# Ordering of work units that share the single auxiliary PSUM bank, with retuned lags and buffer counts in the attention pipeline

A Trainium2 kernel in Tile, reviewed for correctness before it was run.

## The reference

~~~python
import numpy as np
import jax
import jax.numpy as jnp
def _softmax(x, axis=-1):
    return jax.nn.softmax(x, axis=axis)
def _gelu(x):
    return jax.nn.gelu(x, approximate=True)
def _silu(x):
    return jax.nn.silu(x)
def _sigmoid(x):
    return jax.nn.sigmoid(x)
def _layernorm(x, axis=-1, eps=1e-05):
    m = jnp.mean(x, axis=axis, keepdims=True)
    v = jnp.var(x, axis=axis, keepdims=True)
    return (x - m) / jnp.sqrt(v + eps)
def _scatter_add(tgt, idx, src, axis=0):
    return tgt.at[idx].add(src)
def _segment_sum(src, seg, n):
    return jax.ops.segment_sum(src, seg, n)
kernel_name = 'mk_seq_postln_d1_jaxref_r4_085bc8'
def setup_inputs(seed: int=0):
    np.random.seed(seed)
    _w = jnp.asarray
    def _L0_attn_setup():
        import jax, jax.numpy as jnp
        import numpy as np
        D_MODEL = 256
        NUM_HEADS = 16
        D_HEAD = D_MODEL // NUM_HEADS
        LN_EPS = 1e-05
        def apply_rope(x):
            L = x.shape[2]
            inv_freq = 1.0 / 10000.0 ** (jnp.arange(0, D_HEAD, 2, dtype=jnp.float32) / D_HEAD)
            freqs = jnp.arange(L, dtype=jnp.float32)[:, None] * inv_freq[None, :]
            sin = jnp.sin(freqs)[None, None]
            cos = jnp.cos(freqs)[None, None]
            x1 = x[..., ::2]
            x2 = x[..., 1::2]
            rot = jnp.stack([x1 * cos - x2 * sin, x1 * sin + x2 * cos], axis=-1)
            return rot.reshape(x.shape)
        key = jax.random.key(seed)
        ks = jax.random.split(key, 10)
        B, L = (4, 512)
        s = 1.0 / np.sqrt(D_MODEL)
        inp = {'x': jax.random.normal(ks[0], (B, L, D_MODEL), dtype=jnp.float32), 'ln_gamma': jnp.ones((D_MODEL,), jnp.float32), 'ln_beta': jnp.zeros((D_MODEL,), jnp.float32), 'Wq': jax.random.normal(ks[1], (D_MODEL, D_MODEL), jnp.float32) * s, 'bq': jnp.zeros((D_MODEL,), jnp.float32), 'Wk': jax.random.normal(ks[2], (D_MODEL, D_MODEL), jnp.float32) * s, 'bk': jnp.zeros((D_MODEL,), jnp.float32), 'Wv': jax.random.normal(ks[3], (D_MODEL, D_MODEL), jnp.float32) * s, 'bv': jnp.zeros((D_MODEL,), jnp.float32), 'Wo': jax.random.normal(ks[4], (D_MODEL, D_MODEL), jnp.float32) * s, 'bo': jnp.zeros((D_MODEL,), jnp.float32)}
        return inp
    _L0_attn_in = _L0_attn_setup()
    def _L0_ffn_setup():
        import jax, jax.numpy as jnp
        import numpy as np
        DIM = 256
        def _reference_tuple_inner(x, W_r, W_k, W_v, mu_r, mu_k):
            B, T, C = x.shape
            x_prev = jnp.concatenate([jnp.zeros((B, 1, C), x.dtype), x[:, :-1, :]], axis=1)
            xr = mu_r * x + (1.0 - mu_r) * x_prev
            xk = mu_k * x + (1.0 - mu_k) * x_prev
            r = jax.nn.sigmoid(jnp.einsum('btc,dc->btd', xr, W_r))
            k = jnp.einsum('btc,dc->btd', xk, W_k)
            k_act = jnp.square(jax.nn.relu(k))
            out = r * jnp.einsum('btc,dc->btd', k_act, W_v)
            new_state = x[:, -1, :]
            return (out, new_state)
        key = jax.random.key(seed)
        ks = jax.random.split(key, 6)
        B, T, C = (8, 512, DIM)
        x = jax.random.normal(ks[0], (B, T, C), dtype=jnp.float32)
        s = 1.0 / np.sqrt(C)
        W_r = jax.random.uniform(ks[1], (C, C), jnp.float32, -s, s)
        W_k = jax.random.uniform(ks[2], (C, C), jnp.float32, -s, s)
        W_v = jax.random.uniform(ks[3], (C, C), jnp.float32, -s, s)
        mu_r = jax.random.uniform(ks[4], (C,), jnp.float32)
        mu_k = jax.random.uniform(ks[5], (C,), jnp.float32)
        return {'x': x, 'W_r': W_r, 'W_k': W_k, 'W_v': W_v, 'mu_r': mu_r, 'mu_k': mu_k}
    _L0_ffn_in = _L0_ffn_setup()
    _d = {'L0_attn_x': _L0_attn_in['x'], 'L0_attn_ln_gamma': _L0_attn_in['ln_gamma'], 'L0_attn_ln_beta': _L0_attn_in['ln_beta'], 'L0_attn_Wq': _L0_attn_in['Wq'], 'L0_attn_bq': _L0_attn_in['bq'], 'L0_attn_Wk': _L0_attn_in['Wk'], 'L0_attn_bk': _L0_attn_in['bk'], 'L0_attn_Wv': _L0_attn_in['Wv'], 'L0_attn_bv': _L0_attn_in['bv'], 'L0_attn_Wo': _L0_attn_in['Wo'], 'L0_attn_bo': _L0_attn_in['bo'], 'L0_ffn_W_r': _L0_ffn_in['W_r'], 'L0_ffn_W_k': _L0_ffn_in['W_k'], 'L0_ffn_W_v': _L0_ffn_in['W_v'], 'L0_ffn_mu_r': _L0_ffn_in['mu_r'], 'L0_ffn_mu_k': _L0_ffn_in['mu_k']}
    _x0 = _d['L0_attn_x']
    _d['L0_attn_x'] = jax.random.normal(jax.random.fold_in(jax.random.key(seed), 1), (8, 1024, 256), dtype=_x0.dtype)
    del _x0
    return _d
def reference(L0_attn_x, L0_attn_ln_gamma, L0_attn_ln_beta, L0_attn_Wq, L0_attn_bq, L0_attn_Wk, L0_attn_bk, L0_attn_Wv, L0_attn_bv, L0_attn_Wo, L0_attn_bo, L0_ffn_W_r, L0_ffn_W_k, L0_ffn_W_v, L0_ffn_mu_r, L0_ffn_mu_k):
    def _L0_attn_ref(x, ln_gamma, ln_beta, Wq, bq, Wk, bk, Wv, bv, Wo, bo):
        import jax, jax.numpy as jnp
        import numpy as np
        D_MODEL = 256
        NUM_HEADS = 16
        D_HEAD = D_MODEL // NUM_HEADS
        LN_EPS = 1e-05
        def apply_rope(x):
            L = x.shape[2]
            inv_freq = 1.0 / 10000.0 ** (jnp.arange(0, D_HEAD, 2, dtype=jnp.float32) / D_HEAD)
            freqs = jnp.arange(L, dtype=jnp.float32)[:, None] * inv_freq[None, :]
            sin = jnp.sin(freqs)[None, None]
            cos = jnp.cos(freqs)[None, None]
            x1 = x[..., ::2]
            x2 = x[..., 1::2]
            rot = jnp.stack([x1 * cos - x2 * sin, x1 * sin + x2 * cos], axis=-1)
            return rot.reshape(x.shape)
        B, L, _ = x.shape
        mu = jnp.mean(x, axis=-1, keepdims=True)
        var = jnp.mean(jnp.square(x - mu), axis=-1, keepdims=True)
        xn = (x - mu) * jax.lax.rsqrt(var + LN_EPS) * ln_gamma + ln_beta
        def heads(t):
            return t.reshape(B, L, NUM_HEADS, D_HEAD).transpose(0, 2, 1, 3)
        q = heads(xn @ Wq + bq)
        k = heads(xn @ Wk + bk)
        v = heads(xn @ Wv + bv)
        q = apply_rope(q)
        k = apply_rope(k)
        scores = jnp.einsum('bhid,bhjd->bhij', q, k) / jnp.sqrt(jnp.float32(D_HEAD))
        mask = jnp.tril(jnp.ones((L, L), jnp.float32))[None, None]
        scores = scores * mask + (1.0 - mask) * -1000000000.0
        probs = jax.nn.softmax(scores, axis=-1)
        out = jnp.einsum('bhij,bhjd->bhid', probs, v)
        out = out.transpose(0, 2, 1, 3).reshape(B, L, D_MODEL)
        out = out @ Wo + bo
        return x + out
    def _L0_ffn_ref(x, W_r, W_k, W_v, mu_r, mu_k):
        import jax, jax.numpy as jnp
        import numpy as np
        DIM = 256
        def _reference_tuple_inner(x, W_r, W_k, W_v, mu_r, mu_k):
            B, T, C = x.shape
            x_prev = jnp.concatenate([jnp.zeros((B, 1, C), x.dtype), x[:, :-1, :]], axis=1)
            xr = mu_r * x + (1.0 - mu_r) * x_prev
            xk = mu_k * x + (1.0 - mu_k) * x_prev
            r = jax.nn.sigmoid(jnp.einsum('btc,dc->btd', xr, W_r))
            k = jnp.einsum('btc,dc->btd', xk, W_k)
            k_act = jnp.square(jax.nn.relu(k))
            out = r * jnp.einsum('btc,dc->btd', k_act, W_v)
            new_state = x[:, -1, :]
            return (out, new_state)
        return _reference_tuple_inner(x, W_r, W_k, W_v, mu_r, mu_k)[0]
    x = L0_attn_x
    x = _layernorm(x + _L0_attn_ref(x, L0_attn_ln_gamma, L0_attn_ln_beta, L0_attn_Wq, L0_attn_bq, L0_attn_Wk, L0_attn_bk, L0_attn_Wv, L0_attn_bv, L0_attn_Wo, L0_attn_bo), axis=-1)
    x = _layernorm(x + _L0_ffn_ref(x, L0_ffn_W_r, L0_ffn_W_k, L0_ffn_W_v, L0_ffn_mu_r, L0_ffn_mu_k), axis=-1)
    return x
_drawn_inputs = setup_inputs
def setup_inputs(seed=0):
    import zlib
    import numpy as np
    out = dict(_drawn_inputs(seed))
    spreads = {'L0_attn_ln_gamma': (1.0, 0.6),
     'L0_attn_ln_beta': (0.0, 0.1),
     'L0_attn_bq': (0.0, 0.8),
     'L0_attn_bk': (0.0, 0.8),
     'L0_attn_bv': (0.0, 0.1),
     'L0_attn_bo': (0.0, 0.1)}
    factors = {'L0_ffn_W_r': 3.149, 'L0_ffn_mu_r': 6.377}
    for name, (base, spread) in spreads.items():
        noise = np.random.default_rng([zlib.crc32(name.encode()), seed]).standard_normal(out[name].shape)
        drawn = base * np.exp(spread * noise) if base else spread * noise
        out[name] = jnp.asarray(drawn.astype(out[name].dtype))
    for name, factor in factors.items():
        out[name] = (out[name] * factor).astype(out[name].dtype)
    return out
~~~

## The kernel before

This version deadlocked:

~~~text
DeadlockException: Deadlock detected!
Tile ps_nm_1_2_1714 (needed by I-1715, InstMatmult from kernel.py::349) is waiting for a slot of tag 'aux' of pool 'ps_x' (bufs=1); all of that tag's slots are held by ps_k1_2_1708.
If the tiles on a line above must be live at the same time, raise bufs= for their tag or give some of them another tag.
  line 636, in kernel: with tile.TileContext(nc) as tc:
~~~

~~~python
from contextlib import ExitStack
import numpy as np
import concourse.bass as bass
import concourse.tile as tile
from concourse import mybir
from concourse._compat import with_exitstack
from concourse.bass import ds, ts
from concourse.masks import make_identity
F32 = mybir.dt.float32
BF16 = mybir.dt.bfloat16
F32R = mybir.dt.float32r
AF = mybir.ActivationFunctionType
ALU = mybir.AluOpType
AX = mybir.AxisListType
P = 128
LN_EPS = 1e-5
MASK = -4e9
@with_exitstack
def kernel_body(
    ctx: ExitStack,
    tc: tile.TileContext,
    x: bass.AP,
    ln_gamma: bass.AP,
    ln_beta: bass.AP,
    Wq: bass.AP,
    bq: bass.AP,
    Wk: bass.AP,
    bk: bass.AP,
    Wv: bass.AP,
    bv: bass.AP,
    Wo: bass.AP,
    bo: bass.AP,
    W_r: bass.AP,
    W_k: bass.AP,
    W_v: bass.AP,
    mu_r: bass.AP,
    mu_k: bass.AP,
    rope_cos: bass.AP,
    rope_sin: bass.AP,
    out: bass.AP,
):
    nc = tc.nc
    B, L, C = x.shape
    H = 16
    D = C // H
    G = H // 4
    KC = C // P
    TH = 512
    NT = TH // P
    NH = L // TH
    SCALE = 1.0 / float(np.sqrt(D))
    VW = H * (D + 1) + 32 - D - 1
    const = ctx.enter_context(tc.tile_pool(name="const", bufs=1))
    work = ctx.enter_context(tc.tile_pool(name="work", bufs=1))
    dram = ctx.enter_context(tc.tile_pool(name="dram", bufs=1, space=bass.MemoryType.DRAM))
    ps_sc = ctx.enter_context(tc.tile_pool(name="ps_sc", bufs=3, space=bass.MemoryType.PSUM))
    ps_av = ctx.enter_context(tc.tile_pool(name="ps_av", bufs=1, space=bass.MemoryType.PSUM))
    ps_x = ctx.enter_context(tc.tile_pool(name="ps_x", bufs=1, space=bass.MemoryType.PSUM))
    spread = [True]
    def wide_psum(name):
        return ps_sc.tile([P, 2, 512], F32, tag="sc", name=name)
    def aux_psum(name):
        if spread[0]:
            return wide_psum(name)[:, 0, :]
        return ps_x.tile([P, 512], F32, tag="aux", name=name)
    halves = [(b, h) for b in range(B) for h in range(NH)]
    state = [dict() for _ in halves]
    def load_x(s, tag):
        b, h = halves[s]
        t = work.tile([P, NT, C], F32, tag=tag, bufs=2 if tag == "x" else 1, name=f"{tag}_{s}")
        nc.sync.dma_start(t, x[b, ts(h, TH), :].rearrange("(t p) c -> p t c", p=P))
        state[s][tag] = t
    load_x(0, "x")
    ident = const.tile([P, P], F32, tag="ident", name="ident")
    make_identity(nc, ident)
    ident_h = const.tile([P, P], BF16, tag="ident_h", name="ident_h")
    nc.vector.tensor_copy(ident_h, ident)
    mask_q = const.tile([P, P], BF16, tag="mask_q", name="mask_q")
    nc.gpsimd.memset(mask_q, 0.0)
    nc.gpsimd.affine_select(
        out=mask_q, in_=mask_q, compare_op=ALU.is_ge, fill=MASK, base=0,
        pattern=[[-1, P]], channel_multiplier=1,
    )
    neg_half = const.tile([P, NT], F32, tag="neg_half", name="neg_half")
    nc.gpsimd.memset(neg_half, -0.5)
    w_qk = const.tile([P, KC, 2, C], F32, tag="w_qk", name="w_qk")
    for i, w in enumerate((Wq, Wk)):
        nc.sync.dma_start(w_qk[:, :, i, :], w.rearrange("(k p) n -> p k n", p=P))
    b_qk = const.tile([P, 2, 2], F32, tag="b_qk", name="b_qk")
    cols = const.tile([P, 5, KC], F32, tag="cols", name="cols")
    with nc.allow_non_contiguous_dma(reason="vectors of 256"):
        for i, v in enumerate((bq, bk)):
            nc.sync.dma_start(b_qk[:, i, :], v.rearrange("(p two) -> p two", two=2))
        for i, v in enumerate((ln_gamma, ln_beta, mu_r, mu_k, bv)):
            nc.sync.dma_start(cols[:, i, :], v.rearrange("(k p) -> p k", p=P))
    gamma, beta, mur, muk, bvc = (cols[:, i, :] for i in range(5))
    ropes = []
    for nm, src, o in (("cos", rope_cos, 0), ("sin", rope_sin, 1)):
        raw = work.tile([P, L // P, D], F32, tag="raw", bufs=2, name=f"raw_{nm}")
        nc.sync.dma_start(raw, src.rearrange("(t p) d -> p t d", p=P))
        ropes.append((nm, raw, o))
    w_v = const.tile([P, KC, C], F32, tag="w_v", name="w_v")
    nc.sync.dma_start(w_v, Wv.rearrange("(k p) n -> p k n", p=P))
    w_o = const.tile([P, KC, C], F32, tag="w_o", name="w_o")
    nc.sync.dma_start(w_o, Wo.rearrange("(k p) n -> p k n", p=P))
    b_o = const.tile([P, C], F32, tag="b_o", name="b_o")
    nc.sync.dma_start(b_o, bo.partition_broadcast(P))
    w_eo = const.tile([P, KC, 2, 2, P], F32, tag="w_eo", name="w_eo")
    for kc in range(KC):
        nc.vector.tensor_copy(
            w_eo[:, kc, :, :, :], w_qk[:, kc, :, :].rearrange("p w (n two) -> p w two n", two=2)
        )
    tables = []
    for nm, raw, o in ropes:
        wide = work.tile([P, L // P, H, D // 2], F32, tag="HL", bufs=2, name=f"wide_{nm}")
        nc.gpsimd.tensor_copy(
            wide,
            raw.rearrange("p t (i two) -> p t i two", two=2)[:, :, :, o]
            .unsqueeze(2).to_broadcast([P, L // P, H, D // 2]),
        )
        t = const.tile([P, L], F32, tag=f"{nm}T", name=f"{nm}T")
        ps = wide_psum(f"ps_{nm}")
        for i in range(L // P):
            nc.tensor.transpose(
                ps[:, i // 4, ts(i % 4, P)], wide[:, i, :, :].rearrange("p h i -> p (h i)"), ident
            )
        nc.vector.tensor_copy(t, ps.rearrange("p a n -> p (a n)"))
        tables.append(t)
    cosT, sinT = tables
    sel = const.tile([P, 2, P], F32R, tag="sel", name="sel")
    signs = const.tile([P, 2, 2], F32, tag="signs", name="signs")
    nc.vector.tensor_reduce(
        signs, ident.rearrange("p (hh a two) -> p a two hh", hh=2, two=2)[:, 0:2, :, :],
        AX.X, ALU.add,
    )
    nc.vector.tensor_tensor(signs[:, :, 0], signs[:, :, 0], signs[:, :, 1], ALU.subtract)
    nc.vector.tensor_copy(sel, signs[:, :, 0:1].to_broadcast([P, 2, P]))
    wT = []
    for nm, w in (("r", W_r), ("k", W_k), ("v", W_v)):
        raw = work.tile([P, KC, C], F32, tag="z4", bufs=2, name=f"raw_{nm}")
        nc.sync.dma_start(raw, w.rearrange("(k p) c -> p k c", p=P))
        ps = aux_psum(f"ps_w{nm}").rearrange("p (k d) -> p k d", k=KC)
        for kd in range(KC):
            for kc in range(KC):
                nc.tensor.transpose(ps[:, kc, ts(kd, P)], raw[:, kd, ts(kc, P)], ident)
        t = const.tile([P, KC, C], F32, tag=f"wT_{nm}", name=f"wT_{nm}")
        nc.vector.tensor_scalar_mul(t, ps, 0.5 if nm == "v" else 1.0)
        wT.append(t)
    w_rT, w_kT, w_vT = wT
    bv_wide = work.tile([P, KC, P], F32, tag="z4", bufs=2, name="bv_wide")
    nc.vector.tensor_copy(bv_wide, bvc.unsqueeze(2).to_broadcast([P, KC, P]))
    ps = aux_psum("ps_bv")
    for kc in range(KC):
        nc.tensor.matmul(
            ps[:, 0:C], bv_wide[:, kc, :], w_o[:, kc, :], start=(kc == 0), stop=(kc == KC - 1)
        )
    nc.vector.tensor_tensor(b_o, b_o, ps[:, 0:C], ALU.add)
    nc.vector.tensor_scalar_mul(b_o, b_o, 0.5)
    v_augs, negmaxs = [], []
    for i in range(2):
        t = const.tile([P, NT, P], F32, tag=f"negmax{i}", name=f"negmax{i}")
        nc.gpsimd.memset(t, 0.0)
        negmaxs.append(t)
    for i in range(3):
        t = const.tile([P, NT, VW], F32, tag=f"v_aug{i}", name=f"v_aug{i}")
        nc.gpsimd.memset(t, 1.0)
        v_augs.append(t)
    program = []
    def at(key, fn):
        program.append((key, len(program), fn))
    def stats(mv, t, src, name):
        st = work.tile([P, 6], F32, tag="bn", bufs=3, name=name)
        nc.vector.bn_stats(st, src)
        nc.vector.bn_aggr(mv[:, t, :], st)
    def new_mv(name):
        return work.tile([P, NT, 2], F32, tag="mv", bufs=3, name=name)
    def finish_stats(mv, name):
        r = work.tile([P, 2, NT], F32, tag="rstd", bufs=3, name=name)
        nc.vector.tensor_scalar_add(r[:, 1, :], mv[:, :, 1], LN_EPS)
        nc.vector.tensor_scalar_mul(r[:, 0, :], mv[:, :, 0], -1.0)
        nc.gpsimd.tensor_tensor(r[:, 1, :], r[:, 1, :], neg_half, ALU.pow)
        return r
    def normalise(t, tile_, r):
        nc.gpsimd.tensor_scalar(
            tile_[:, t, :], tile_[:, t, :], r[:, 0, t : t + 1], r[:, 1, t : t + 1],
            ALU.add, ALU.mult,
        )
    def add_pre(s, t0, t1):
        b, h = halves[s]
        st = state[s]
        def u(f, fn):
            at(t0 + (t1 - t0) * f, fn)
        if s > 0:
            at(t0 - 2.0, lambda: load_x(s, "x"))
        def stat(t):
            if t == 0:
                st["mv0"] = new_mv(f"mv0_{s}")
            stats(st["mv0"], t, st["x"][:, t, :], f"bn0_{s}_{t}")
            if t == NT - 1:
                st["r0"] = finish_stats(st["mv0"], f"r0_{s}")
        for t in range(NT):
            u(0.03 * t, lambda t=t: stat(t))
        for t in range(NT):
            u(0.12 + 0.02 * t, lambda t=t: normalise(t, st["x"], st["r0"]))
        def to_channels():
            st["xnT"] = work.tile([P, KC, TH], F32, tag="xnT", name=f"xnT_{s}")
            ps = wide_psum(f"ps_z_{s}")
            for kc in range(KC):
                for t in range(NT):
                    nc.tensor.transpose(ps[:, kc, ts(t, P)], st["x"][:, t, ts(kc, P)], ident)
            for kc in range(KC):
                nc.scalar.activation(
                    st["xnT"][:, kc, :], ps[:, kc, :], AF.Identity,
                    scale=gamma[:, kc : kc + 1], bias=beta[:, kc : kc + 1],
                )
        u(0.24, to_channels)
        tabs = [t[:, ts(h, TH)] for t in (cosT, sinT)]
        for i, nm in enumerate("qk"):
            f0 = 0.30 + 0.24 * i
            tmp = [None, None]
            def project(eo, kc, i=i, nm=nm):
                if kc == 0:
                    st["ps", i, eo] = aux_psum(f"ps_{nm}{eo}_{s}")
                nc.tensor.matmul(
                    st["ps", i, eo], w_eo[:, kc, i, eo, :], st["xnT"][:, kc, :],
                    start=(kc == 0), stop=(kc == KC - 1),
                )
            def turn(eo, i=i, nm=nm, tmp=tmp):
                ps = st["ps", i, eo]
                t = work.tile([P, 2, TH], F32, tag="rope", bufs=2, name=f"rope_{nm}{eo}_{s}")
                for j in range(2):
                    nc.vector.scalar_tensor_tensor(
                        t[:, j, :], ps, b_qk[:, i, eo : eo + 1], tabs[(eo + j) % 2],
                        ALU.add, ALU.mult,
                    )
                tmp[eo] = t
            def rotated(j, i=i, nm=nm, tmp=tmp):
                e, o = tmp
                nc.gpsimd.tensor_tensor(
                    e[:, j, :], e[:, j, :], o[:, j, :], ALU.subtract if j == 0 else ALU.add
                )
            def high(i=i, nm=nm, tmp=tmp):
                hl = work.tile([P, 4, TH], F32R, tag="HL", bufs=2, name=f"HL_{nm}_{s}")
                v = hl.rearrange("p (a b) n -> p a b n", a=2)
                st["H", i], st["L", i] = (
                    (v[:, 0, :, :], v[:, 1, :, :]) if i == 0 else (v[:, :, 0, :], v[:, :, 1, :])
                )
                st["HL", i] = hl
                nc.scalar.copy(st["H", i], tmp[0])
            def low(j, i=i, nm=nm, tmp=tmp):
                nc.gpsimd.tensor_tensor(
                    st["L", i][:, j, :], tmp[0][:, j, :], st["H", i][:, j, :].bitcast(F32),
                    ALU.subtract,
                )
            def write(i=i, nm=nm):
                hl = st["HL", i].bitcast(F32)
                if i == 0:
                    d = dram.tile([P, 4, TH], F32, tag=f"dq{s}", name=f"dq_{s}")
                    nc.sync.dma_start(d, hl)
                else:
                    d = dram.tile([P, 2, 4, TH], F32, tag=f"dk{s}", name=f"dk_{s}")
                    for r in range(2):
                        nc.sync.dma_start(d[:, r, :, :], hl)
                st["d", i] = d
            u(f0, lambda f=project: f(0, 0))
            u(f0 + 0.03, lambda f=project: f(0, 1))
            u(f0 + 0.04, lambda f=turn: f(0))
            u(f0 + 0.08, lambda f=project: f(1, 0))
            u(f0 + 0.11, lambda f=project: f(1, 1))
            u(f0 + 0.12, lambda f=turn: f(1))
            u(f0 + 0.16, lambda f=rotated: f(0))
            u(f0 + 0.18, lambda f=rotated: f(1))
            u(f0 + 0.21, high)
            u(f0 + 0.25, lambda f=low: f(0))
            u(f0 + 0.27, lambda f=low: f(1))
            u(f0 + 0.29, write)
        def project_v(tp, t):
            if t == 0:
                st["psv", tp] = aux_psum(f"ps_v_{s}_{tp}")
                st["v"] = v_augs[s % 3]
            for kc in range(KC):
                nc.tensor.matmul(
                    st["psv", tp][:, ts(t, C)], st["xnT"][:, kc, ts(2 * tp + t, P)],
                    w_v[:, kc, :], start=(kc == 0), stop=(kc == KC - 1),
                )
            if t == 1:
                nc.scalar.copy(
                    st["v"][:, 2 * tp : 2 * tp + 2, 0 : H * (D + 1)]
                    .rearrange("p t (h d) -> p t h d", h=H)[:, :, :, 0:D],
                    st["psv", tp].rearrange("p (t h d) -> p t h d", t=2, h=H),
                )
        for tp in range(2):
            u(0.80 + 0.10 * tp, lambda tp=tp: project_v(tp, 0))
            u(0.84 + 0.10 * tp, lambda tp=tp: project_v(tp, 1))
    def load_group(s, g):
        b, h = halves[s]
        q = work.tile([P, 2, TH], F32R, tag="q", bufs=5, name=f"q_{s}_{g}")
        dq = state[s]["d", 0].rearrange("p a n -> (p a) n")
        for pr in range(2):
            nc.sync.dma_start(
                q[:, pr, :].bitcast(F32),
                dq[ts(2 * g + pr, 64), :].unsqueeze(1).to_broadcast([64, 2, TH]),
            )
        state[s]["q", g] = q
        for c in range(h + 1):
            k = work.tile([P, 2, TH], F32R, tag="k", bufs=6, name=f"k_{s}_{g}_{c}")
            dk = state[s - h + c]["d", 1].rearrange("p r a n -> (p r a) n")
            nc.sync.dma_start(
                k.bitcast(F32), dk[ts(g, 2 * P), :].rearrange("(r p) n -> p r n", p=P)
            )
            state[s]["k", g, c] = k
    def max_item(s, g, t, c, pr):
        b, h = halves[s]
        st = state[s]
        if (t, c, pr) == (0, 0, 0):
            st["mx", g] = work.tile([P, NT, NH, 4], F32, tag="mx", bufs=2, name=f"mx_{s}_{g}")
        diag = c == h
        n = (t + 1) * P if diag else TH
        q, k = st["q", g], st["k", g, c]
        ps = wide_psum(f"ps_m_{s}_{g}_{t}_{c}_{pr}")
        for hh in range(2):
            r = 64 * hh
            nc.tensor.matmul(
                ps[:, hh, 0:n], q[r : r + 64, pr, ts(t, P)], k[r : r + 64, pr, 0:n],
                start=True, stop=not diag,
            )
        if diag:
            for hh in range(2):
                nc.tensor.matmul(ps[:, hh, n - P : n], ident_h, mask_q, start=False, stop=True)
        nc.vector.tensor_reduce(
            st["mx", g][:, t, c, 2 * pr : 2 * pr + 2], ps[:, :, 0:n], AX.X, ALU.max
        )
    def split_max(s, g):
        b, h = halves[s]
        mx = state[s]["mx", g]
        m = mx[:, :, 0, :]
        if h > 0:
            nc.vector.tensor_tensor(m, m, mx[:, :, 1, :], ALU.max)
        m = m.rearrange("p t (a hh) -> p t hh a", hh=2)
        nm = negmaxs[(s * G + g) % 2]
        v = nm.rearrange("p t (hh a two) -> p t hh a two", hh=2, two=2)
        hi, lo = v[:, :, :, 0:2, 0], v[:, :, :, 0:2, 1]
        nc.vector.tensor_scalar_mul(hi.bitcast(F32R), m, -1.0)
        nc.vector.tensor_tensor(lo.bitcast(F32R), m, hi, ALU.add)
    def seed(s, g):
        nm = negmaxs[(s * G + g) % 2]
        ps = aux_psum(f"ps_nm_{s}_{g}")
        for t in range(NT):
            nc.tensor.transpose(ps[:, ts(t, P)], nm[:, t, :], ident)
        sd = work.tile([P, TH], F32R, tag="sd", bufs=5, name=f"sd_{s}_{g}")
        nc.scalar.copy(sd, ps)
        state[s]["sd", g] = sd
    def exp_item(s, g, j, pr):
        b, h = halves[s]
        st = state[s]
        c, kt = j // NT, j % NT
        diag = c == h
        q0 = kt * P if diag else 0
        q, k, sd = st["q", g], st["k", g, c], st["sd", g]
        ps = wide_psum(f"ps_s_{s}_{g}_{j}_{pr}")
        for hh in range(2):
            r = 64 * hh
            nc.tensor.matmul(
                ps[:, hh, q0:TH], sel[r : r + 64, pr, :], sd[r : r + 64, q0:TH],
                start=True, stop=False,
            )
        for hh in range(2):
            r = 64 * hh
            nc.tensor.matmul(
                ps[:, hh, q0:TH], k[r : r + 64, pr, ts(kt, P)], q[r : r + 64, pr, q0:TH],
                start=False, stop=True,
            )
        pb = work.tile([P, 2, TH], F32, tag="pb", bufs=PB, name=f"pb_{s}_{g}_{j}_{pr}")
        nc.scalar.activation(pb[:, :, q0:TH], ps[:, :, q0:TH], AF.Exp, scale=SCALE)
        if diag:
            d = pb[:, :, q0 : q0 + P]
            nc.gpsimd.affine_select(
                out=d, in_=d, compare_op=ALU.is_ge, fill=0.0, base=0,
                pattern=[[0, 2], [1, P]], channel_multiplier=-1,
            )
        st["pb", g, j, pr] = pb
    def weigh(s, g, j):
        b, h = halves[s]
        st = state[s]
        c, kt = j // NT, j % NT
        q0 = kt * P if c == h else 0
        if j == 0:
            st["av", g] = ps_av.tile([P, TH], F32, tag="av", name=f"ps_av_{s}_{g}")
        v = state[s - h + c]["v"]
        for hd in range(4):
            nc.tensor.matmul(
                st["av", g][hd * 32 : hd * 32 + 32, q0:TH],
                v[:, kt, ds((4 * g + hd) * (D + 1), 32)],
                st["pb", g, j, hd // 2][:, hd % 2, q0:TH],
                start=(j == 0), stop=(j == (h + 1) * NT - 1),
            )
    def flush(s, g):
        st = state[s]
        u = work.tile([P, TH], F32, tag="u", bufs=2, name=f"u_{s}_{g}")
        nc.scalar.copy(u, st["av", g])
        if g == 0:
            st["du"] = dram.tile([G, P, TH], F32, tag=f"du{s}", name=f"du_{s}")
        nc.sync.dma_start(st["du"][g, :, :], u)
    def sums_in(s):
        st = state[s]
        sm = work.tile([P, 64], F32, tag="sums", bufs=2, name=f"sums_{s}")
        du = st["du"].rearrange("g (hh r) n -> (g hh) r n", hh=4)
        nc.sync.dma_start(sm, du[:, D, :].rearrange("h (c n) -> h c n", c=8))
        st["sums"] = sm
        o = work.tile([P, KC, TH], F32, tag="o", name=f"o_{s}")
        for kc in range(KC):
            nc.sync.dma_start(o[:, kc, :], du[8 * kc : 8 * kc + 8, 0:D, :])
        st["oT"] = o
    def sums_out(s):
        st = state[s]
        nc.vector.reciprocal(st["sums"], st["sums"])
        dr = dram.tile([H, TH], F32, tag=f"dr{s}", name=f"dr_{s}")
        nc.sync.dma_start(dr.rearrange("h (c n) -> (h c) n", c=8), st["sums"])
        rb = work.tile([P, KC, TH], F32, tag="rb", name=f"rb_{s}")
        for kc in range(KC):
            nc.sync.dma_start(
                rb[:, kc, :],
                dr[8 * kc : 8 * kc + 8, :].unsqueeze(1).to_broadcast([8, D, TH]),
            )
        st["rb"] = rb
    def divide(s, kc):
        o = state[s]["oT"][:, kc, :]
        nc.gpsimd.tensor_tensor(o, o, state[s]["rb"][:, kc, :], ALU.mult)
    def add_post(s, t0, t1):
        b, h = halves[s]
        st = state[s]
        def u(f, fn):
            at(t0 + (t1 - t0) * f, fn)
        u(-0.2, lambda: load_x(s, "xr"))
        u(-0.03, lambda: divide(s, 0))
        u(-0.01, lambda: divide(s, 1))
        def residual(t):
            xt = st["xr"][:, 2 * t : 2 * t + 2, :]
            nc.gpsimd.tensor_tensor(xt, xt, b_o.unsqueeze(1).to_broadcast([P, 2, C]), ALU.add)
        for t in range(2):
            u(-0.08 + 0.02 * t, lambda t=t: residual(t))
        def project(nm, tp, t, src, w):
            if t == 0:
                st["ps", nm, tp] = aux_psum(f"ps_{nm}_{s}_{tp}")
            for kc in range(KC):
                nc.tensor.matmul(
                    st["ps", nm, tp][:, ts(t, C)], st[src][:, kc, ts(2 * tp + t, P)], w[:, kc, :],
                    start=(kc == 0), stop=(kc == KC - 1),
                )
            return st["ps", nm, tp].rearrange("p (t c) -> p t c", t=2), slice(2 * tp, 2 * tp + 2)
        def project_o(tp, t):
            ps, sl = project("wo", tp, t, "oT", w_o)
            if t == 1:
                if tp == 0:
                    st["y"] = work.tile([P, NT, C], F32, tag="y", name=f"y_{s}")
                    st["mv1"] = new_mv(f"mv1_{s}")
                nc.vector.scalar_tensor_tensor(
                    st["y"][:, sl, :], st["xr"][:, sl, :], 2.0, ps, ALU.mult, ALU.add
                )
        def stat(key, t):
            stats(st[key], t, st["y"][:, t, :], f"bn{key}_{s}_{t}")
        for tp in range(2):
            f = 0.10 * tp
            u(f, lambda tp=tp: project_o(tp, 0))
            u(f + 0.04, lambda tp=tp: project_o(tp, 1))
            u(f + 0.07, lambda tp=tp: stat("mv1", 2 * tp))
            u(f + 0.08, lambda tp=tp: stat("mv1", 2 * tp + 1))
        def rstd(key):
            st["r" + key] = finish_stats(st[key], f"r{key}_{s}")
        u(0.20, lambda: rstd("mv1"))
        for t in range(NT):
            u(0.23 + 0.015 * t, lambda t=t: normalise(t, st["y"], st["rmv1"]))
        def h_channels():
            hT = work.tile([P, KC, TH + 1], F32, tag="hT", name=f"hT_{s}")
            if h == 0:
                nc.gpsimd.memset(hT[:, :, 0:1], 0.0)
            else:
                nc.gpsimd.tensor_copy(hT[:, :, 0:1], state[s - 1]["last"])
            ps = wide_psum(f"ps_h_{s}")
            for kc in range(KC):
                for t in range(NT):
                    nc.tensor.transpose(ps[:, kc, ts(t, P)], st["y"][:, t, ts(kc, P)], ident)
            nc.scalar.copy(hT[:, :, 1 : TH + 1], ps)
            if h == 0:
                st["last"] = work.tile([P, KC, 1], F32, tag="last", name=f"last_{s}")
                nc.gpsimd.tensor_copy(st["last"], hT[:, :, TH : TH + 1])
            st["hT"] = hT
        u(0.33, h_channels)
        def difference(kc):
            if kc == 0:
                st["xr_"] = work.tile([P, KC, TH], F32, tag="xr_", name=f"xr__{s}")
                st["xk_"] = work.tile([P, KC, TH], F32, tag="xk_", name=f"xk__{s}")
            hT = st["hT"][:, kc, :]
            nc.gpsimd.tensor_tensor(
                st["xr_"][:, kc, :], hT[:, 1 : TH + 1], hT[:, 0:TH], ALU.subtract
            )
        def mixed(dst, mu, kc):
            nc.vector.scalar_tensor_tensor(
                st[dst][:, kc, :], st["xr_"][:, kc, :], mu[:, kc : kc + 1],
                st["hT"][:, kc, 0:TH], ALU.mult, ALU.add,
            )
        for kc in range(KC):
            u(0.38 + 0.03 * kc, lambda kc=kc: difference(kc))
            u(0.42 + 0.03 * kc, lambda kc=kc: mixed("xk_", muk, kc))
            u(0.49 + 0.03 * kc, lambda kc=kc: mixed("xr_", mur, kc))
        def keys(dc, kc):
            if kc == 0:
                st["ps", "k", dc] = aux_psum(f"ps_kk_{s}_{dc}")
            ps = st["ps", "k", dc]
            nc.tensor.matmul(
                ps, w_kT[:, kc, ts(dc, P)], st["xk_"][:, kc, :],
                start=(kc == 0), stop=(kc == KC - 1),
            )
            if kc == KC - 1:
                if dc == 0:
                    st["ka"] = work.tile([P, KC, TH], F32, tag="ka", name=f"ka_{s}")
                ka = st["ka"][:, dc, :]
                nc.scalar.activation(ka, ps, AF.Relu)
                nc.gpsimd.tensor_tensor(ka, ka, ka, ALU.mult)
        for dc in range(KC):
            for kc in range(KC):
                u(0.49 + 0.08 * dc + 0.03 * kc, lambda dc=dc, kc=kc: keys(dc, kc))
        def gate(tp, t):
            ps, sl = project("r", tp, t, "xr_", w_rT)
            if t == 1:
                if tp == 0:
                    st["rg"] = work.tile([P, NT, C], F32, tag="rg", name=f"rg_{s}")
                nc.scalar.activation(st["rg"][:, sl, :], ps, AF.Tanh, scale=0.5)
        def value(tp, t):
            ps, sl = project("v", tp, t, "ka", w_vT)
            if t == 1:
                r, y = st["rg"][:, sl, :], st["y"][:, sl, :]
                nc.vector.scalar_tensor_tensor(r, r, 1.0, ps, ALU.add, ALU.mult)
                nc.gpsimd.tensor_tensor(y, y, r, ALU.add)
        for tp in range(2):
            for t in range(2):
                u(0.64 + 0.08 * tp + 0.04 * t, lambda tp=tp, t=t: gate(tp, t))
                u(0.80 + 0.08 * tp + 0.04 * t, lambda tp=tp, t=t: value(tp, t))
        def stat2(t):
            if t == 0:
                st["mv2"] = new_mv(f"mv2_{s}")
            stat("mv2", t)
        for t in range(NT):
            u(0.90 + 0.01 * (t % 2) + 0.08 * (t // 2), lambda t=t: stat2(t))
        u(1.0, lambda: rstd("mv2"))
        for t in range(NT):
            u(1.03 + 0.015 * t, lambda t=t: normalise(t, st["y"], st["rmv2"]))
        u(
            1.1,
            lambda: nc.sync.dma_start(
                out[b, ts(h, TH), :].rearrange("(t p) c -> p t c", p=P), st["y"]
            ),
        )
    LEAD, LEAD0, RAMP = 8.0, 3.8, 10.0
    LAG, PB = 3, 6
    def max_key(m):
        return m - (LEAD0 + (LEAD - LEAD0) * min(1.0, m / RAMP))
    m = e = 0.0
    exps = []
    ends = {}
    for s, (b, h) in enumerate(halves):
        for g in range(G):
            at(max_key(m) - 2.0, lambda s=s, g=g: load_group(s, g))
            for c in range(h + 1):
                for t in range(NT):
                    n = (t + 1) if c == h else NT
                    for pr in range(2):
                        m += 0.125 * n
                        at(
                            max_key(m - 0.0625 * n),
                            lambda s=s, g=g, t=t, c=c, pr=pr: max_item(s, g, t, c, pr),
                        )
            at(max_key(m) + 0.3, lambda s=s, g=g: split_max(s, g))
            at(max_key(m) + 0.8, lambda s=s, g=g: seed(s, g))
            for j in range((h + 1) * NT):
                n = NT - j % NT if j // NT == h else NT
                for pr in range(2):
                    e += 0.125 * n
                    exps.append((e - 0.0625 * n, s, g, j, pr))
    for i, (key, s, g, j, pr) in enumerate(exps):
        at(key, lambda s=s, g=g, j=j, pr=pr: exp_item(s, g, j, pr))
        if pr == 1:
            later = exps[i + LAG][0] if i + LAG < len(exps) else e + 0.1 * (i + LAG - len(exps) + 1)
            at(later + 0.01, lambda s=s, g=g, j=j: weigh(s, g, j))
            if j == (halves[s][1] + 1) * NT - 1:
                at(later + 0.05, lambda s=s, g=g: flush(s, g))
                if g == G - 1:
                    ends[s] = later
    for s in range(len(halves)):
        at(ends[s] + 0.7, lambda s=s: sums_in(s))
        at(ends[s] + 1.4, lambda s=s: sums_out(s))
    per = e / B
    for b in range(B):
        o = b * per
        if b == 0:
            add_pre(0, -12.0, -6.0)
            add_pre(1, -4.5, -0.5)
        else:
            add_pre(2 * b, o - 18.5, o - 11.0)
            add_pre(2 * b + 1, o - 10.0, o - 0.5)
        add_post(2 * b, ends[2 * b] + 2.6, o + 19.0)
        add_post(2 * b + 1, ends[2 * b + 1] + 2.6, o + per + 10.5)
    with tc.manual_schedule():
        for key, _, fn in sorted(program, key=lambda k: k[:2]):
            spread[0] = key < -0.5 or key > e + 1.5
            fn()
_INS = [
    "L0_attn_x", "L0_attn_ln_gamma", "L0_attn_ln_beta", "L0_attn_Wq", "L0_attn_bq",
    "L0_attn_Wk", "L0_attn_bk", "L0_attn_Wv", "L0_attn_bv", "L0_attn_Wo", "L0_attn_bo",
    "L0_ffn_W_r", "L0_ffn_W_k", "L0_ffn_W_v", "L0_ffn_mu_r", "L0_ffn_mu_k",
]
def _rope_tables(length, d_head):
    inv_freq = np.float32(1.0) / np.power(
        np.float32(10000.0), np.arange(0, d_head, 2, dtype=np.float32) / np.float32(d_head)
    )
    freqs = np.arange(length, dtype=np.float32)[:, None] * inv_freq.astype(np.float32)[None, :]
    cos, sin = np.cos(freqs), np.sin(freqs)
    return (
        np.ascontiguousarray(np.stack([cos, cos], axis=-1).reshape(length, d_head), np.float32),
        np.ascontiguousarray(np.stack([-sin, sin], axis=-1).reshape(length, d_head), np.float32),
    )
def kernel(**inputs):
    import concourse.bacc as _bacc
    from concourse.bass_utils import run_bass_kernel_spmd as _run
    nc = _bacc.Bacc("TRN2", target_bir_lowering=False, num_devices=1)
    named = {name: np.ascontiguousarray(inputs[name]) for name in _INS}
    shape = named["L0_attn_x"].shape
    named["rope_cos"], named["rope_sin"] = _rope_tables(shape[1], shape[2] // 16)
    arrays, args = {}, []
    for name, a in named.items():
        arrays[f"in_{name}_dram"] = a
        args.append(
            nc.dram_tensor(f"in_{name}_dram", a.shape, mybir.dt.from_np(a.dtype), kind="ExternalInput").ap()
        )
    args.append(nc.dram_tensor("out_0_dram", shape, F32, kind="ExternalOutput").ap())
    with tile.TileContext(nc) as tc:
        kernel_body(tc, *args)
    r = _run(nc, [arrays], core_ids=[0])
    return r.results[0]["out_0_dram"]
~~~

## The change

The change sets out to remove the build deadlock on PSUM tag `aux`. Every group of program items that opens, fills and drains one auxiliary tile becomes a named unit, and `in_order` holds back other units until the open one has closed. The shared `ps_x` bank is now used as soon as the max pass starts. SBUF is rebalanced from `sd` (5 to 3) to `pb` (6 to 7), so the weighted-value matmuls can trail the exponentials by four items instead of three.

~~~diff
--- before.py
+++ after.py
@@ -165,10 +165,32 @@
         t = const.tile([P, NT, VW], F32, tag=f"v_aug{i}", name=f"v_aug{i}")
         nc.gpsimd.memset(t, 1.0)
         v_augs.append(t)
     program = []
-    def at(key, fn):
-        program.append((key, len(program), fn))
+    def at(key, fn, unit=None, last=False):
+        program.append((key, len(program), fn, unit, last))
+    def in_order():
+        held, waiting = None, []
+        for key, _, fn, unit, last in sorted(program, key=lambda k: k[:2]):
+            todo = [(fn, unit, last)]
+            if unit is not None and held is not None and unit != held:
+                waiting += todo
+                continue
+            while todo:
+                fn, unit, last = todo.pop(0)
+                yield key, fn
+                if unit is not None:
+                    held = None if last else unit
+                    if last:
+                        while waiting and held is None:
+                            item = waiting.pop(0)
+                            yield key, item[0]
+                            held = None if item[2] else item[1]
+                        if held is not None:
+                            rest = [w for w in waiting if w[1] == held]
+                            waiting = [w for w in waiting if w[1] != held]
+                            todo += rest
+        assert not waiting and held is None
     def stats(mv, t, src, name):
         st = work.tile([P, 6], F32, tag="bn", bufs=3, name=name)
         nc.vector.bn_stats(st, src)
         nc.vector.bn_aggr(mv[:, t, :], st)
@@ -187,10 +209,10 @@
         )
     def add_pre(s, t0, t1):
         b, h = halves[s]
         st = state[s]
-        def u(f, fn):
-            at(t0 + (t1 - t0) * f, fn)
+        def u(f, fn, *unit):
+            at(t0 + (t1 - t0) * f, fn, *unit)
         if s > 0:
             at(t0 - 2.0, lambda: load_x(s, "x"))
         def stat(t):
             if t == 0:
@@ -261,14 +283,13 @@
                     d = dram.tile([P, 2, 4, TH], F32, tag=f"dk{s}", name=f"dk_{s}")
                     for r in range(2):
                         nc.sync.dma_start(d[:, r, :, :], hl)
                 st["d", i] = d
-            u(f0, lambda f=project: f(0, 0))
-            u(f0 + 0.03, lambda f=project: f(0, 1))
-            u(f0 + 0.04, lambda f=turn: f(0))
-            u(f0 + 0.08, lambda f=project: f(1, 0))
-            u(f0 + 0.11, lambda f=project: f(1, 1))
-            u(f0 + 0.12, lambda f=turn: f(1))
+            for eo in range(2):
+                n = f"{nm}{eo}_{s}"
+                u(f0 + 0.08 * eo, lambda f=project, eo=eo: f(eo, 0), n)
+                u(f0 + 0.08 * eo + 0.03, lambda f=project, eo=eo: f(eo, 1), n)
+                u(f0 + 0.08 * eo + 0.04, lambda f=turn, eo=eo: f(eo), n, True)
             u(f0 + 0.16, lambda f=rotated: f(0))
             u(f0 + 0.18, lambda f=rotated: f(1))
             u(f0 + 0.21, high)
             u(f0 + 0.25, lambda f=low: f(0))
@@ -289,10 +310,10 @@
                     .rearrange("p t (h d) -> p t h d", h=H)[:, :, :, 0:D],
                     st["psv", tp].rearrange("p (t h d) -> p t h d", t=2, h=H),
                 )
         for tp in range(2):
-            u(0.80 + 0.10 * tp, lambda tp=tp: project_v(tp, 0))
-            u(0.84 + 0.10 * tp, lambda tp=tp: project_v(tp, 1))
+            u(0.80 + 0.10 * tp, lambda tp=tp: project_v(tp, 0), f"v{tp}_{s}")
+            u(0.84 + 0.10 * tp, lambda tp=tp: project_v(tp, 1), f"v{tp}_{s}", True)
     def load_group(s, g):
         b, h = halves[s]
         q = work.tile([P, 2, TH], F32R, tag="q", bufs=5, name=f"q_{s}_{g}")
         dq = state[s]["d", 0].rearrange("p a n -> (p a) n")
@@ -346,9 +367,9 @@
         nm = negmaxs[(s * G + g) % 2]
         ps = aux_psum(f"ps_nm_{s}_{g}")
         for t in range(NT):
             nc.tensor.transpose(ps[:, ts(t, P)], nm[:, t, :], ident)
-        sd = work.tile([P, TH], F32R, tag="sd", bufs=5, name=f"sd_{s}_{g}")
+        sd = work.tile([P, TH], F32R, tag="sd", bufs=3, name=f"sd_{s}_{g}")
         nc.scalar.copy(sd, ps)
         state[s]["sd", g] = sd
     def exp_item(s, g, j, pr):
         b, h = halves[s]
@@ -428,10 +449,10 @@
         nc.gpsimd.tensor_tensor(o, o, state[s]["rb"][:, kc, :], ALU.mult)
     def add_post(s, t0, t1):
         b, h = halves[s]
         st = state[s]
-        def u(f, fn):
-            at(t0 + (t1 - t0) * f, fn)
+        def u(f, fn, *unit):
+            at(t0 + (t1 - t0) * f, fn, *unit)
         u(-0.2, lambda: load_x(s, "xr"))
         u(-0.03, lambda: divide(s, 0))
         u(-0.01, lambda: divide(s, 1))
         def residual(t):
@@ -460,10 +481,10 @@
         def stat(key, t):
             stats(st[key], t, st["y"][:, t, :], f"bn{key}_{s}_{t}")
         for tp in range(2):
             f = 0.10 * tp
-            u(f, lambda tp=tp: project_o(tp, 0))
-            u(f + 0.04, lambda tp=tp: project_o(tp, 1))
+            u(f, lambda tp=tp: project_o(tp, 0), f"o{tp}_{s}")
+            u(f + 0.04, lambda tp=tp: project_o(tp, 1), f"o{tp}_{s}", True)
             u(f + 0.07, lambda tp=tp: stat("mv1", 2 * tp))
             u(f + 0.08, lambda tp=tp: stat("mv1", 2 * tp + 1))
         def rstd(key):
             st["r" + key] = finish_stats(st[key], f"r{key}_{s}")
@@ -518,9 +539,12 @@
                 nc.scalar.activation(ka, ps, AF.Relu)
                 nc.gpsimd.tensor_tensor(ka, ka, ka, ALU.mult)
         for dc in range(KC):
             for kc in range(KC):
-                u(0.49 + 0.08 * dc + 0.03 * kc, lambda dc=dc, kc=kc: keys(dc, kc))
+                u(
+                    0.49 + 0.08 * dc + 0.03 * kc, lambda dc=dc, kc=kc: keys(dc, kc),
+                    f"k{dc}_{s}", kc == KC - 1,
+                )
         def gate(tp, t):
             ps, sl = project("r", tp, t, "xr_", w_rT)
             if t == 1:
                 if tp == 0:
@@ -533,10 +557,11 @@
                 nc.vector.scalar_tensor_tensor(r, r, 1.0, ps, ALU.add, ALU.mult)
                 nc.gpsimd.tensor_tensor(y, y, r, ALU.add)
         for tp in range(2):
             for t in range(2):
-                u(0.64 + 0.08 * tp + 0.04 * t, lambda tp=tp, t=t: gate(tp, t))
-                u(0.80 + 0.08 * tp + 0.04 * t, lambda tp=tp, t=t: value(tp, t))
+                f = 0.64 + 0.08 * tp + 0.04 * t
+                u(f, lambda tp=tp, t=t: gate(tp, t), f"r{tp}_{s}", t == 1)
+                u(f + 0.16, lambda tp=tp, t=t: value(tp, t), f"w{tp}_{s}", t == 1)
         def stat2(t):
             if t == 0:
                 st["mv2"] = new_mv(f"mv2_{s}")
             stat("mv2", t)
@@ -551,9 +576,9 @@
                 out[b, ts(h, TH), :].rearrange("(t p) c -> p t c", p=P), st["y"]
             ),
         )
     LEAD, LEAD0, RAMP = 8.0, 3.8, 10.0
-    LAG, PB = 3, 6
+    LAG, PB = 4, 7
     def max_key(m):
         return m - (LEAD0 + (LEAD - LEAD0) * min(1.0, m / RAMP))
     m = e = 0.0
     exps = []
@@ -570,9 +595,9 @@
                             max_key(m - 0.0625 * n),
                             lambda s=s, g=g, t=t, c=c, pr=pr: max_item(s, g, t, c, pr),
                         )
             at(max_key(m) + 0.3, lambda s=s, g=g: split_max(s, g))
-            at(max_key(m) + 0.8, lambda s=s, g=g: seed(s, g))
+            at(max_key(m) + 0.8, lambda s=s, g=g: seed(s, g), f"nm{g}_{s}", True)
             for j in range((h + 1) * NT):
                 n = NT - j % NT if j // NT == h else NT
                 for pr in range(2):
                     e += 0.125 * n
@@ -600,10 +625,10 @@
             add_pre(2 * b + 1, o - 10.0, o - 0.5)
         add_post(2 * b, ends[2 * b] + 2.6, o + 19.0)
         add_post(2 * b + 1, ends[2 * b + 1] + 2.6, o + per + 10.5)
     with tc.manual_schedule():
-        for key, _, fn in sorted(program, key=lambda k: k[:2]):
-            spread[0] = key < -0.5 or key > e + 1.5
+        for key, fn in in_order():
+            spread[0] = key < max_key(0.0) or key > e + 1.5
             fn()
 _INS = [
     "L0_attn_x", "L0_attn_ln_gamma", "L0_attn_ln_beta", "L0_attn_Wq", "L0_attn_bq",
     "L0_attn_Wk", "L0_attn_bk", "L0_attn_Wv", "L0_attn_bv", "L0_attn_Wo", "L0_attn_bo",
~~~

## The check

The check is the build for the chip, then a run in the instruction-level simulator with its race detector on. The run must end, and the outputs must be finite and agree with the reference within bounds. The ways it can end:

A. it passes
B. a data race: two accesses to the same memory (SBUF, PSUM or DRAM) that nothing orders, a PSUM bank conflict among them
C. a semaphore race: a wait that different increments can meet, or an increment or clear that is not ordered with a wait and can change what the wait sees
D. deadlock or hang: instructions wait on each other for ever, whether the build finds the cycle, the simulator stops, or the run times out
E. NaN or inf turns up in an output or on the way
F. wrong values: finite, but they differ from the reference by more than the check allows
G. a read of memory that was never written or still holds another tile's data, or an access out of bounds
H. the build refuses the kernel: no space, an operand or instruction that the hardware rules do not allow, or a check of the builder such as low-precision accumulation
I. the chip stops the program with an error

## The review, before the run

Times below are program keys relative to `o = 36*b`. One batch is 4·2.5 + 4·6.5 = 36, and `e` ends at 288.

**Aux bank.** All users inside the manual schedule are now units: q/k projections, `project_v`, `project_o`, `keys`, `gate`, `value` and `seed`.
- Pre units run at 19.75–24.55 and 28.85–34.93. Post units run at 4.16–9.99 and 14.35–18.63. These blocks never overlap one another.
- Seeds fall at 0.3, 2.8, 9.3, 15.8, 22.3, 28.8, 31.3 and 33.8. Four of them land inside an open unit: 9.3 in `w0`, 22.3 in pre `k1` (the reported deadlock), 31.3 in `k0` and 33.8 in `v0`.
- Each of those is deferred by at most 0.21, and its first `exp_item` comes at least 0.7 later. No non-unit item overtakes its producer.
- The name `k0_{s}` serves both pre and post of one `s`, but at distant times. The final assert holds.

**`sd`, 3 slots.** At 33.8 the live tiles are odd g3, even g0 and even g1. The next seed, at 36.3, follows odd g3's last read at 35.9375. The start ramp also fits: the seed at 2.8 follows g0's last read at 2.4375.

**`pb`, 7 slots.** `weigh` for the pair ending at item i follows exp item i+4, so six tiles are live. That is safe.

**`q` 5, `k` 6.** Both are exactly full at key 36.0, when the odd g0 group loads. The older group's last read is at 35.9375.

**`ps_av`.** The flush at `exps[i+4]+0.05` precedes the next group's first `weigh` at `exps[i+6]+0.01`.

**PSUM and SBUF space.** Banks are 3·2 + 1 + 1 = 8. SBUF comes to about 211.7 kB per partition, unchanged by the swap. The Trainium skill's SBUF page gives about 208 KiB (212,992 bytes) usable, so it is tight but fits.

**`xnT`, `rope`, `HL`, `y`, `o`, `rb`, `hT`.** Each last read precedes the next first write in program order.

**`v_augs`, the least trusted place.** There are three fixed const tiles, chosen by `st["v"] = v_augs[s % 3]`. They have no slot release, so only program order protects the old contents. Half s = 2b and half s = 2b+3 share a tile. The first is still read during half 2b+1 through `v = state[s - h + c]["v"]` with c = 0.

- Writer: `add_pre(2 * b + 1, o - 10.0, o - 0.5)` for the next batch spans 26 to 35.5. `project_v(1, 1)` sits at f = 0.94, which is 26 + 9.5·0.94 = 34.93. It copies into blocks 2 and 3. No unit is open then to delay it.
- Reader: g = 3 of half 2b+1 starts at 29.5. Its items have keys j3p1 33.25, j4p0 33.75, j4p1 34.25, j5p0 34.6875 and j5p1 35.0625.
- `weigh(j=3)` follows item i+LAG. With LAG = 3 it sat at 34.6975, before the copy. With `LAG, PB = 4, 7` it sits at 35.0725, after the copy.
- `weigh(j=2)` at 34.26 still precedes 34.93. `weigh(j=1)` at 33.26 precedes the tp = 0 copy at 33.98. Only j = 3 crosses.

The matmul for kt = 3 therefore multiplies by the V of batch b+1, tokens 896–1023, instead of batch b, tokens 384–511. Tile takes this as an ordinary read after write, so nothing races, hangs or is unwritten.

It affects b = 0..6, heads 12–15 and every query in the second half. The ones column is intact, so the denominators stay right and the outputs stay finite. 128 of 513–1024 keys get unrelated values in four of sixteen heads. After `Wo` and the layer norm that is roughly 0.1 on outputs of order one, across almost half the rows.

**Numerics elsewhere.** The hi/lo split of q·k pairs all four products. The seed adds hi − lo = −max. Future keys are zeroed after the exponential. The half-scaled `w_vT` with tanh equals the sigmoid gate. No fault found.

Chances: A 7%, B 1%, C 1%, D 5%, E 1%, F 80%, G 1%, H 3%, I 1%.
Forecast: F

## The result

The version gave wrong values.

~~~text
output 0 (8, 1024, 256): relative error 3.526e-02 (under 2e-2 is asked for); farthest at (6, 727, 20): 0.6925801038742065 for 1.6378157138824463
~~~

## The repair

A later version passed the same check. Against the failing version:

~~~diff
--- before.py
+++ after.py
@@ -83,7 +83,7 @@
     )
     neg_half = const.tile([P, NT], F32, tag="neg_half", name="neg_half")
     nc.gpsimd.memset(neg_half, -0.5)
-    w_qk = const.tile([P, KC, 2, C], F32, tag="w_qk", name="w_qk")
+    w_qk = work.tile([P, KC, 2, C], F32, tag="HL", bufs=2, name="w_qk")
     for i, w in enumerate((Wq, Wk)):
         nc.sync.dma_start(w_qk[:, :, i, :], w.rearrange("(k p) n -> p k n", p=P))
     b_qk = const.tile([P, 2, 2], F32, tag="b_qk", name="b_qk")
@@ -161,7 +161,7 @@
         t = const.tile([P, NT, P], F32, tag=f"negmax{i}", name=f"negmax{i}")
         nc.gpsimd.memset(t, 0.0)
         negmaxs.append(t)
-    for i in range(3):
+    for i in range(4):
         t = const.tile([P, NT, VW], F32, tag=f"v_aug{i}", name=f"v_aug{i}")
         nc.gpsimd.memset(t, 1.0)
         v_augs.append(t)
@@ -298,7 +298,7 @@
         def project_v(tp, t):
             if t == 0:
                 st["psv", tp] = aux_psum(f"ps_v_{s}_{tp}")
-                st["v"] = v_augs[s % 3]
+                st["v"] = v_augs[s % 4]
             for kc in range(KC):
                 nc.tensor.matmul(
                     st["psv", tp][:, ts(t, C)], st["xnT"][:, kc, ts(2 * tp + t, P)],
~~~

## Which parts matter

Each of these was run through the same check:

- only the part of the repair at lines 86 to 86 (from `w_qk = const.tile([P, KC, 2, C], F32, tag="w_qk", name="w_qk")`) of the failing version: gave wrong values, as before
- only the part of the repair at lines 164 to 164 (from `for i in range(3):`) of the failing version: was refused by the build ("ValueError: Not enough space for pool "work" with 160.09375 kb per partition, max_allocated=0 in MemoryType.SB. There was 156.6875 kb per partition left /   Pool allocated at kernel.py:54 /   line 662, in kernel: kernel_body(tc, *args)")
- only the part of the repair at lines 301 to 301 (from `st["v"] = v_augs[s % 3]`) of the failing version: was refused by the build ("IndexError: list index out of range /   line 662, in kernel: kernel_body(tc, *args) /   line 631, in kernel_body: fn()")
- the repair without its part at lines 86 to 86 (from `w_qk = const.tile([P, KC, 2, C], F32, tag="w_qk", name="w_qk")`) of the failing version: was refused by the build ("ValueError: Not enough space for pool "work" with 160.09375 kb per partition, max_allocated=0 in MemoryType.SB. There was 156.6875 kb per partition left /   Pool allocated at kernel.py:54 /   line 662, in kernel: kernel_body(tc, *args)")
- the repair without its part at lines 164 to 164 (from `for i in range(3):`) of the failing version: was refused by the build ("IndexError: list index out of range /   line 662, in kernel: kernel_body(tc, *args) /   line 631, in kernel_body: fn()")
- the repair without its part at lines 301 to 301 (from `st["v"] = v_augs[s % 3]`) of the failing version: gave wrong values, as before

## Why

**The fault.** The V tiles are three fixed const tiles, chosen by `st["v"] = v_augs[s % 3]`. Halves 2b and 2b+3 therefore share one tile. Nothing releases it, so the old V survives only if its last reader comes before the new writer in program order. `LAG, PB = 4, 7` moved that reader past the writer.

The keys below are relative to the start of batch b. A batch lasts 4·2.5 + 4·6.5 = 36.

- Writer: `add_pre(2 * b + 1, o - 10.0, o - 0.5)`, called for batch b+1, spans 26 to 35.5. `project_v(1, 1)` has f = 0.84 + 0.10 = 0.94, so its key is 26 + 9.5·0.94 = 34.93. Its scalar copy replaces blocks 2 and 3 of the tile.
- Reader: in group 3 of half 2b+1, `v = state[s - h + c]["v"]` with c = 0 reads half 2b's V. `weigh` for j = 3 follows the item j3p1 at 33.25 by LAG items. The next items are 33.75, 34.25, 34.6875 and 35.0625.
- With LAG 3 the read sits at 34.6975, before the copy. With LAG 4 it sits at 35.0725, after it.
- `weigh` for j = 2 moves to 34.26, still before 34.93. The copy for tp = 0 at 33.98 comes after `weigh` for j = 1 at 33.26. Only j = 3 crosses.

So block kt = 3 of heads 12–15 is weighed with batch b+1's V (tokens 896–1023) in place of batch b's (tokens 384–511). This affects every query of the second half, for b = 0 to 6. The ones column is intact, so the result stays finite. The dependency is an ordinary write followed by a read, so no race or stale-tile report arises. The farthest element, (6, 727, 20), lies in batch 6 and in the second half, as this predicts.

**The repair.** `for i in range(4):` and `st["v"] = v_augs[s % 4]` cure the fault together. Halves s and s+4 now share a tile, and half s+4 belongs to batch b+2, whose preparation, apart from its load of x, starts no earlier than key 36 + 17.5 = 53.5. Batch b's last `weigh` is at 37.57, four items into the next batch.

The runs of parts agree. The repair without the index line gave wrong values as before. The index line alone failed with `IndexError: list index out of range`.

The `w_qk` line does not cure the values: alone it gave wrong values as before. It makes room. One V tile takes 4·287·4 = 4592 bytes. Without the move the build lacked 160.09375 − 156.6875 = 3.40625 kb. Placing the 4096-byte `w_qk` in an existing 8192-byte `HL` slot frees enough.

The `in_order` units and the new `spread` threshold play no part in this reuse: no other unit is open to delay `project_v(1, 1)`.

**Not settled.** Returning LAG to 3 should also keep the read before the copy, by about 0.23 of a key; this is not run. No run isolates LAG, and the earlier version deadlocked before it could give values. No run compares single tiles or heads.

## On a chip

The fault would do the same harm on a chip: the matmul would read the next batch's V from a properly written tile, with nothing to report an error. This rests on the order of reads and writes in the code; no chip run is shown.

## The review in hindsight

The forecast was right, in letter and in cause. The deciding step was treating `v_augs[s % 3]` as a buffer without slot release, and then placing its last reader and next writer on one key axis: "With LAG = 3 it sat at 34.6975, before the copy. With `LAG, PB = 4, 7` it sits at 35.0725, after the copy."

Checking each neighbour (j = 1 and 2, both tp copies) showed that exactly one block crosses. The batches and rows it named contain the farthest element of the tool's report, and the repair gave the V tiles one more slot.

One real weakness is the size of the error. "After `Wo` and the layer norm that is roughly 0.1 on outputs of order one" was given without a derivation. The measured overall relative error was 3.526e-02, above the 2e-2 bound by less than a factor of two, while the farthest element is off by about 0.95. The step from wrong values to a failed check was therefore less secure than the text made it sound.

## What to carry to other kernels

When a change lengthens the lag of a consumer, recompute the last read of every buffer that is rotated by hand with an index modulo a count, and compare it with the next write into the same buffer. Such a buffer has no slot release, so under Tile a crossing is an ordinary dependency and may show as nothing but wrong values. Raising the lag and the pool that visibly depends on it is not enough: here `pb` grew with `LAG`, and the V tiles did not. An added buffer must also fit, and the build's space message gives the shortfall to free.
